# A change to a kernel

A Trainium2 kernel in Tile for eight cores. Each change is traced through the code before it is run; then its result is given, and at the end why.

## The inputs

From the reference program:

~~~python
kernel_name = 'mk_sandwich_d1_jaxref_r8_5503b9'
~~~

The reference program's inputs, by name, type and shape, before any split over the cores:

~~~text
L0_attn_inputs: bfloat16 [1, 2048, 512]
L0_attn_conv_w: bfloat16 [3, 512, 384]
L0_attn_conv_b: bfloat16 [384]
L0_attn_wq: bfloat16 [128, 16, 64]
L0_attn_bq: bfloat16 [16, 64]
L0_attn_wk: bfloat16 [128, 16, 64]
L0_attn_bk: bfloat16 [16, 64]
L0_attn_wv: bfloat16 [128, 16, 64]
L0_attn_bv: bfloat16 [16, 64]
L0_attn_wo: bfloat16 [16, 64, 128]
L0_attn_bo: bfloat16 [128]
L0_attn_proj_w: bfloat16 [128, 512]
L0_attn_proj_b: bfloat16 [512]
L0_ffn_W: bfloat16 [512, 512]
L0_ffn_b: bfloat16 [512]
L0_ffn_A: bfloat16 [8, 16, 512]
L0_ffn_B: bfloat16 [8, 512, 16]
L0_ffn_router_W: bfloat16 [8, 512]
L0_ffn_router_b: bfloat16 [8]
~~~

## The kernel

This version passes the check below.

~~~python
import numpy as np
import concourse.bass as bass
import concourse.tile as tile
from concourse import mybir
from concourse.libnrt import PhysicalAddress, get_dma_mask_from_physical, logical_to_physical_core_id
BF = mybir.dt.bfloat16
F32 = mybir.dt.float32
ALU = mybir.AluOpType
ACT = mybir.ActivationFunctionType
AX = mybir.AxisListType
N_CORES = 8
L, DM, W, H, DH = 2048, 512, 128, 16, 64
TOK = L // N_CORES
NEG = -8.0e9
EPS = 1e-5
Q_START, Q_END = 107, L - 1
GROUPS = [list(range(N_CORES))]
def input_shard_spec():
    return {}
def route(arm):
    rank = arm.logical % N_CORES
    first = arm.logical - rank
    me = arm.pa.phys
    to = []
    for r in range(N_CORES):
        ph = logical_to_physical_core_id(first + r, arm.node_id_4, trn_type="TRN2")
        pa = PhysicalAddress.from_phys(ph)
        to.append((pa.rid, pa.pnc, get_dma_mask_from_physical(me, ph), get_dma_mask_from_physical(ph, me)))
    return rank, to
def kernel(tc, ins, outs):
    nc = tc.nc
    out = outs[0]
    x_d = ins["L0_attn_inputs"]
    tab = np.zeros((N_CORES, 128, 4), np.float32)
    for r in range(N_CORES):
        for t in range(2):
            g = r * TOK + t * 128 + np.arange(128)
            tab[r, :, t] = ((g >= Q_START) & (g < Q_END)).astype(np.float32)
        tab[r, 0, 2] = float(r > 0)
        tab[r, 1, 2] = float(r < N_CORES - 1)
    tab_d = nc.inline_tensor(tab, name="masktab")
    ET = mybir.EngineType
    with (
        tc.sbuf_pool(name="sb", bufs=1) as sb,
        tc.sbuf_pool(name="wk", bufs=2) as wk,
        tc.sbuf_pool(name="pp", bufs=4) as ppool,
        tc.psum_pool(name="psc", bufs=4) as psc,
        tc.psum_pool(name="pso", bufs=2) as pso,
        tc.psum_pool(name="psm", bufs=2) as psm,
        tc.manual_schedule(engines={ET.PE, ET.DVE, ET.Activation, ET.Pool}),
    ):
        ident = sb.tile([128, 128], BF, name="ident")
        nc.gpsimd.memset(ident[:], 0.0)
        nc.gpsimd.affine_select(out=ident[:], in_=ident[:], compare_op=ALU.not_equal, fill=1.0,
                                base=0, pattern=[[-1, 128]], channel_multiplier=1)
        cw = sb.tile([128, 3, 4, 3 * W], BF, name="cw")
        cwv = ins["L0_attn_conv_w"].rearrange("k (c p) o -> p k c o", p=128)
        nc.scalar.dma_start(out=cw[:, 1], in_=cwv[:, 1])
        pid = nc.sync.partition_id()
        pid_a = nc.scalar.partition_id()
        xt = sb.tile([128, 2, DM], BF, name="xt")
        for t in range(2):
            nc.sync.dma_start(out=xt[:, t, :], in_=x_d[0, bass.ds(pid * TOK + t * 128, 128), :])
        xh = sb.tile([2, DM], BF, name="xh")
        nc.scalar.dma_start(out=xh[0:1, :], in_=x_d[0, bass.ds((pid_a * TOK + (L - 1)) % L, 1), :])
        nc.scalar.dma_start(out=xh[1:2, :], in_=x_d[0, bass.ds((pid_a * TOK + TOK) % L, 1), :])
        nc.sync.dma_start(out=cw[:, 0], in_=cwv[:, 0])
        nc.sync.dma_start(out=cw[:, 2], in_=cwv[:, 2])
        mt = sb.tile([128, 4], F32, name="mt")
        nc.sync.dma_start(out=mt[:], in_=tab_d[bass.ds(pid, 1), :, :].rearrange("o p c -> (o p) c"))
        rows = sb.tile([20, 128], BF, name="rows")
        nc.gpsimd.dma_start(out=rows[0:3, :], in_=ins["L0_attn_conv_b"].rearrange("(r c) -> r c", c=128))
        nc.gpsimd.dma_start(out=rows[3:11, :], in_=ins["L0_attn_bq"].rearrange("(j h) e -> j (h e)", h=2))
        nc.gpsimd.dma_start(out=rows[11:19, :], in_=ins["L0_attn_bk"].rearrange("(j h) e -> j (h e)", h=2))
        nc.gpsimd.dma_start(out=rows[19:20, :], in_=ins["L0_attn_bo"].rearrange("(r c) -> r c", c=128))
        wq = sb.tile([128, H * DH], BF, name="wq")
        wk_ = sb.tile([128, H * DH], BF, name="wk_")
        wv = sb.tile([128, H * DH], BF, name="wv")
        nc.gpsimd.dma_start(out=wq[:], in_=ins["L0_attn_wq"].rearrange("w h e -> w (h e)"))
        nc.gpsimd.dma_start(out=wk_[:], in_=ins["L0_attn_wk"].rearrange("w h e -> w (h e)"))
        pw = sb.tile([128, DM], BF, name="pw")
        nc.sync.dma_start(out=pw[:], in_=ins["L0_attn_proj_w"][:, :])
        brow = sb.tile([2, DM], BF, name="brow")
        nc.sync.dma_start(out=brow[0:1, :], in_=ins["L0_attn_proj_b"].rearrange("(r c) -> r c", r=1))
        nc.sync.dma_start(out=brow[1:2, :], in_=ins["L0_ffn_b"].rearrange("(r c) -> r c", r=1))
        nc.sync.dma_start(out=wv[:], in_=ins["L0_attn_wv"].rearrange("w h e -> w (h e)"))
        wo = sb.tile([128, 8, W], BF, name="wo")
        nc.sync.dma_start(out=wo[:].rearrange("p (g i) d -> p g (i d)", g=2),
                          in_=ins["L0_attn_wo"].rearrange("(g a) e d -> g (a e d)", g=2).rearrange("g (p f) -> p g f", p=128))
        bvT = sb.tile([128, 8], BF, name="bvT")
        nc.sync.dma_start(out=bvT[:].rearrange("p (g i) -> p g i", g=2),
                          in_=ins["L0_attn_bv"].rearrange("(g a) e -> g (a e)", g=2).rearrange("g (p i) -> p g i", p=128))
        wf = sb.tile([128, 4, DM], BF, name="wf")
        nc.sync.dma_start(out=wf[:], in_=ins["L0_ffn_W"].rearrange("(c p) d -> p c d", p=128))
        bfm = sb.tile([128, 8, 4, 16], BF, name="bfm")
        nc.sync.dma_start(out=bfm[:].rearrange("p e c r -> p e (c r)"), in_=ins["L0_ffn_B"].rearrange("e (p c) r -> p e (c r)", c=4))
        af = sb.tile([128, DM], BF, name="af")
        nc.sync.dma_start(out=af[:], in_=ins["L0_ffn_A"].rearrange("e r d -> (e r) d"))
        rw = sb.tile([8, DM], BF, name="rw")
        nc.sync.dma_start(out=rw[:], in_=ins["L0_ffn_router_W"][:, :])
        rb = sb.tile([128, 8], BF, name="rb")
        nc.sync.dma_start(out=rb[:], in_=ins["L0_ffn_router_b"].rearrange("(r c) -> r c", r=1).to_broadcast([128, 8]))
        warm = sb.tile([128, 512], BF, name="warm")
        nc.vector.memset(warm[:], 0.0)
        mhalf = sb.tile([128, 1], F32, name="mhalf")
        nc.vector.memset(mhalf[:], -0.5)
        mcol = sb.tile([128, 1], BF, name="mcol")
        nc.vector.memset(mcol[:], -1.0 / DM)
        junk = sb.tile([128, 6, DM], BF, name="junk")
        nc.scalar.activation(junk[0:1, 0, 0:1], mhalf[0:1, :], ACT.Exp)
        negmax = [sb.tile([128, 128], BF, name=f"negmax{u}") for u in range(4)]
        for u in range(4):
            nc.vector.memset(negmax[u][:], 0.0)
        def spin(n, w=512):
            wps = psm.tile([128, 512], F32, name="wps", tag="misc")
            for _ in range(n):
                nc.tensor.matmul(wps[:, 0:w], warm[:, 0:128], warm[:, 0:w], start=True, stop=True)
        spin(13)
        def rstd(ss, n, name):
            ve = wk.tile([n, 1], F32, name=name + "v")
            nc.gpsimd.tensor_scalar(ve[:], ss, 1.0 / DM, EPS, op0=ALU.mult, op1=ALU.add)
            r = wk.tile([n, 1], F32, name=name)
            nc.gpsimd.tensor_tensor(r[:], ve[:], mhalf[0:n, :], op=ALU.pow)
            return r
        xnT = sb.tile([128, 4, TOK + 2], BF, name="xnT")
        nmean, mvs, rs = [], [], []
        for t in range(2):
            st = wk.tile([128, 6], F32, name="st")
            nc.vector.bn_stats(st[:], xt[:, t, :])
            mv = sb.tile([128, 2], F32, name=f"mv{t}")
            nc.vector.bn_aggr(mv[:], st[:])
            mvs.append(mv)
            ve = wk.tile([128, 1], F32, name="ve")
            nc.vector.tensor_scalar_add(ve[:], mv[:, 1:2], EPS)
            r = wk.tile([128, 1], F32, name="r1")
            nc.gpsimd.tensor_tensor(r[:], ve[:], mhalf[:], op=ALU.pow)
            rs.append(r)
        hs1 = wk.tile([2, 1], F32, name="hs1")
        nc.scalar.activation(junk[0:2, 0, :], xh[:], ACT.Identity, scale=-1.0 / DM, accum_out=hs1[:])
        hs2 = wk.tile([2, 1], F32, name="hs2")
        nc.scalar.activation(junk[0:2, 1, :], xh[:], ACT.Square, bias=hs1[:], accum_out=hs2[:])
        rh = rstd(hs2[:], 2, "rh")
        rh2 = wk.tile([2, 1], F32, name="rh2")
        nc.gpsimd.tensor_tensor(rh2[:], rh[:], mt[0:2, 2:3], op=ALU.mult)
        for t in range(2):
            nm = sb.tile([128, 1], F32, name=f"nmean{t}")
            nc.gpsimd.tensor_scalar_mul(nm[:], mvs[t][:, 0:1], -1.0)
            nmean.append(nm)
        cmask = sb.tile([128, 4, 128], BF, name="cmask")
        nc.gpsimd.memset(cmask[:], 0.0)
        nc.gpsimd.affine_select(out=cmask[:], in_=cmask[:], compare_op=ALU.is_ge, fill=NEG,
                                base=0, pattern=[[0, 4], [-1, 128]], channel_multiplier=1)
        pwc = sb.tile([128, DM], BF, name="pwc")
        browc = sb.tile([2, DM], BF, name="browc")
        pms = sb.tile([128, 1], F32, name="pms")
        bms = sb.tile([2, 1], F32, name="bms")
        def proj_sums():
            nc.scalar.activation(junk[:, 2, :], pw[:], ACT.Identity, scale=-1.0 / DM, accum_out=pms[:])
            nc.scalar.activation(junk[0:2, 3, :], brow[:], ACT.Identity, scale=-1.0 / DM, accum_out=bms[:])
        def proj_centre():
            nc.vector.tensor_scalar_add(pwc[:], pw[:], pms[:])
            nc.vector.tensor_scalar_add(browc[:], brow[:], bms[:])
        cps = [psc.tile([128, TOK], F32, name=f"cps{o}", tag="sc") for o in range(3)]
        def conv_mid(t):
            ts = slice(t * 128, (t + 1) * 128)
            for o in range(3):
                for c in range(4):
                    nc.tensor.matmul(cps[o][:, ts], cw[:, 1, c, o * W:(o + 1) * W], xnT[:, c, 1 + t * 128:129 + t * 128],
                                     start=(t == 0 and c == 0), stop=False)
        def conv(k, o, first, last):
            for c in range(4):
                nc.tensor.matmul(cps[o][:], cw[:, k, c, o * W:(o + 1) * W], xnT[:, c, k:k + TOK],
                                 start=first and c == 0, stop=last and c == 3)
        for t in range(2):
            xn = wk.tile([128, DM], BF, name="xn")
            nc.vector.tensor_scalar(xn[:], xt[:, t, :], mvs[t][:, 0:1], rs[t][:], op0=ALU.subtract, op1=ALU.mult)
            tp = psm.tile([128, 4, 128], BF, name="tp", tag="misc")
            for c in range(4):
                nc.tensor.transpose(tp[:, c, :], xn[:, c * 128:(c + 1) * 128], ident[:])
            if t == 0:
                nc.scalar.copy(xnT[:, :, 1:129], tp[:])
            else:
                nc.vector.tensor_copy(xnT[:, :, 129:257], tp[:])
        conv_mid(0)
        conv_mid(1)
        xhn = wk.tile([2, DM], BF, name="xhn")
        nc.vector.tensor_scalar(xhn[:], xh[:], hs1[:], rh2[:], op0=ALU.add, op1=ALU.mult)
        tph = psm.tile([128, 4, 2], BF, name="tph", tag="misc")
        for c in range(4):
            nc.tensor.transpose(tph[:, c, :], xhn[:, c * 128:(c + 1) * 128], ident[0:2, 0:2])
        nc.vector.tensor_copy(xnT[:, :, 0:TOK + 2:TOK + 1], tph[:])
        cols = sb.tile([128, 20], F32, name="cols")
        tpb = psm.tile([128, 20], BF, name="tpb", tag="misc")
        nc.tensor.transpose(tpb[:], rows[:], ident[0:20, 0:20])
        nc.vector.tensor_copy(cols[:], tpb[:])
        proj_sums()
        proj_centre()
        for o in range(3):
            conv(0, o, False, False)
        qT, kT, vT = [sb.tile([128, TOK], BF, name=f"qkv{o}") for o in range(3)]
        conv(2, 0, False, True)
        nc.vector.tensor_scalar_add(qT[:], cps[0][:], cols[:, 0:1])
        conv(2, 1, False, True)
        nc.scalar.activation(kT[:], cps[1][:], ACT.Identity, bias=cols[:, 1:2])
        conv(2, 2, False, True)
        qh = sb.tile([128, 8, TOK], BF, name="qh")
        kh = sb.tile([128, 8, TOK], BF, name="kh")
        vh = sb.tile([128, 2, H, DH + 1], BF, name="vh")
        nc.gpsimd.memset(vh[:, :, :, DH:DH + 1], 1.0)
        hps = {}
        def heads(i, pool, tag):
            for w, wt, xT in (("q", wq, qT), ("k", wk_, kT)):
                ps = hps[w, i] = pool.tile([128, 2, TOK], F32, name="h" + w, tag=tag)
                for d in range(2):
                    j = 2 * i + d
                    nc.tensor.matmul(ps[:, d, :], wt[:, j * 128:(j + 1) * 128], xT[:], start=True, stop=True)
        def q_evac(i):
            nc.vector.tensor_tensor(qh[:, 2 * i:2 * i + 2, :], hps["q", i][:],
                                    cols[:, 3 + 2 * i:5 + 2 * i].unsqueeze(2).to_broadcast([128, 2, TOK]), op=ALU.add)
        def k_evac(i):
            for d in range(2):
                j = 2 * i + d
                nc.scalar.activation(kh[:, j, :], hps["k", i][:, d, :], ACT.Identity, bias=cols[:, 11 + j:12 + j])
        vps = {}
        def vheads(b, n, pool, tag):
            ps = vps[b, n] = pool.tile([128, 512], F32, name="vps", tag=tag)
            nc.tensor.matmul(ps[:], vT[:, b * 128:(b + 1) * 128], wv[:, n * 512:(n + 1) * 512], start=True, stop=True)
        def v_evac(b, n):
            ps = vps[b, n]
            nc.scalar.copy(vh[:, b, n * 8:n * 8 + 8, 0:DH], ps[:].rearrange("p (h e) -> p h e", e=DH))
        oT = sb.tile([128, 8, TOK], BF, name="oT")
        onat = [sb.tile([128, 8, 2, 64], BF, name=f"onat{b}") for b in range(2)]
        nmTs = [sb.tile([128, 128], BF, name=f"nmT{u}") for u in range(4)]
        sc_t, st_t, o_t, pts = {}, {}, {}, {}
        def scores(u):
            b, g = divmod(u, 2)
            bs = slice(b * 128, (b + 1) * 128)
            s2 = [psc.tile([128, 4, 128], F32, name=f"s{par}", tag="sc") for par in range(2)]
            for par in range(2):
                nc.tensor.matmul(s2[par][:], ident[:], cmask[:], start=True, stop=False)
            for i in range(4):
                for par in range(2):
                    hs = slice(par * 64, par * 64 + 64)
                    j = g * 4 + i
                    nc.tensor.matmul(s2[par][:, i, :], qh[hs, j, bs], kh[hs, j, bs], start=False, stop=(i == 3))
            sc_t[u] = s2
        def rowmax(u):
            for par in range(2):
                nc.vector.tensor_reduce(negmax[u][:, par * 64:par * 64 + 4], sc_t[u][par][:], axis=AX.X, op=ALU.max, negate=True)
        def maxT(u):
            tpm = psm.tile([128, 128], BF, name="tpm", tag="misc")
            nc.tensor.transpose(tpm[:], negmax[u][:], ident[:])
            nc.vector.tensor_copy(nmTs[u][:], tpm[:])
        def scoresT(u):
            b, g = divmod(u, 2)
            bs = slice(b * 128, (b + 1) * 128)
            s2 = [psc.tile([128, 4, 128], F32, name=f"t{par}", tag="sc") for par in range(2)]
            for i in range(4):
                for par in range(2):
                    hs = slice(par * 64, par * 64 + 64)
                    j = g * 4 + i
                    nc.tensor.matmul(s2[par][:, i, :], kh[hs, j, bs], qh[hs, j, bs], start=True, stop=False)
                    nc.tensor.matmul(s2[par][:, i, :], ident[hs, par * 64 + i:par * 64 + i + 1].to_broadcast([64, 128]), nmTs[u][hs, :],
                                     start=False, stop=True)
            st_t[u] = s2
        def expsel(u):
            for par in range(2):
                p = ppool.tile([128, 4, 128], BF, name="p")
                nc.scalar.activation(p[:], st_t[u][par][:], ACT.Exp, scale=0.125)
                nc.gpsimd.affine_select(out=p[:], in_=p[:], compare_op=ALU.is_ge, fill=0.0,
                                        base=0, pattern=[[0, 4], [1, 128]], channel_multiplier=-1)
                pts[u, par] = p
        def pv(u):
            b, g = divmod(u, 2)
            for par in range(2):
                p = pts[u, par]
                o = pso.tile([128, 4, 65], F32, name="o")
                for i in range(4):
                    h = 2 * (g * 4 + i) + par
                    nc.tensor.matmul(o[:, i, :], p[:, i, :], vh[:, b, h, :], start=True, stop=True)
                o_t[u, par] = o
        def norm(u):
            b, g = divmod(u, 2)
            for par in range(2):
                o = o_t[u, par]
                rec = wk.tile([128, 4], F32, name="rec")
                nc.vector.reciprocal(rec[:], o[:, :, 64])
                nc.vector.tensor_tensor(onat[b][:, g * 4:g * 4 + 4, par, :], o[:, :, 0:64], rec[:].unsqueeze(2).to_broadcast([128, 4, 64]), op=ALU.mult)
        to_t = {}
        def outT(u):
            b, g = divmod(u, 2)
            bs = slice(b * 128, (b + 1) * 128)
            tpo = psm.tile([128, 4, 128], BF, name="tpo", tag="misc")
            for i in range(4):
                nc.tensor.transpose(tpo[:, i, :], onat[b][:, g * 4:g * 4 + 4].rearrange("p j a (c i) -> p i (j a c)", i=4)[:, i, :], ident[:])
            to_t[u] = tpo
        def out_evac(u, eng):
            b, g = divmod(u, 2)
            (nc.scalar.copy if eng is nc.scalar else eng.tensor_copy)(oT[:, g * 4:g * 4 + 4, b * 128:(b + 1) * 128], to_t[u][:])
        fmn = sb.tile([128, 5], F32, name="fmn")
        wfT = sb.tile([128, 5, DM], BF, name="wfT")
        bfp = sb.tile([128, 4, 128], BF, name="bfp")
        def wsrc(dc, oc):
            return wf[:, oc, dc * 128:(dc + 1) * 128] if dc < 4 else bfp[:, oc, :]
        def ffn_means():
            ps = psm.tile([128, 5], F32, name="wmean", tag="misc")
            for dc in range(5):
                for oc in range(4):
                    nc.tensor.matmul(ps[:, dc:dc + 1], wsrc(dc, oc), mcol[:], start=(dc == 0 and oc == 0), stop=(dc == 4 and oc == 3))
            nc.vector.tensor_copy(fmn[:], ps[:])
        def ffn_prep(dc, eng):
            tp = psm.tile([128, 4, 128], BF, name="tpw", tag="misc")
            for oc in range(4):
                nc.tensor.transpose(tp[:, oc, :], wsrc(dc, oc), ident[:])
            dst = wfT[:, dc, :].rearrange("p (a b) -> p a b", a=4) if dc < 4 else wfT[:, dc, :].rearrange("p (b a) -> p a b", a=4)
            if eng is nc.scalar:
                nc.scalar.activation(dst, tp[:], ACT.Identity, bias=fmn[:, dc:dc + 1])
            else:
                nc.vector.tensor_scalar_add(dst, tp[:], fmn[:, dc:dc + 1])
        afT = sb.tile([128, 4, 128], BF, name="afT")
        rT = sb.tile([128, 4, 8], BF, name="rT")
        def ar_prep():
            tp = psm.tile([128, 4, 128], BF, name="tpa", tag="misc")
            for dc in range(4):
                nc.tensor.transpose(tp[:, dc, :], af[:, dc * 128:(dc + 1) * 128], ident[:])
            nc.scalar.copy(afT[:], tp[:])
            tp = psm.tile([128, 4, 8], BF, name="tpr", tag="misc")
            for c in range(4):
                nc.tensor.transpose(tp[:, c, :], rw[:, c * 128:(c + 1) * 128], ident[0:8, 0:8])
            nc.scalar.copy(rT[:], tp[:])
        bo2 = sb.tile([128, 1], F32, name="bo2")
        def bo_prep():
            bops = psm.tile([128, 1], F32, name="bops", tag="misc")
            for j in range(8):
                nc.tensor.matmul(bops[:], wo[:, j, :], bvT[:, j:j + 1], start=(j == 0), stop=(j == 7))
            nc.vector.tensor_tensor(bo2[:], bops[:], cols[:, 19:20], op=ALU.add)
        x1 = sb.tile([128, 2, DM], F32, name="x1")
        xn2T = sb.tile([128, 4, TOK], BF, name="xn2T")
        xn2s = [sb.tile([128, DM], BF, name=f"xn2_{b}") for b in range(2)]
        aTs = [sb.tile([128, 128], BF, name=f"aT{b}") for b in range(2)]
        sst = [[sb.tile([128, 1], F32, name=f"ss{b}{i}") for i in range(3)] for b in range(2)]
        ys, r_y, r_2 = {}, {}, {}
        def wo_mm(b):
            aps = psm.tile([128, 128], F32, name="aps", tag="misc")
            for j in range(8):
                nc.tensor.matmul(aps[:], wo[:, j, :], oT[:, j, b * 128:(b + 1) * 128], start=(j == 0), stop=(j == 7))
            nc.scalar.activation(aTs[b][:], aps[:], ACT.Identity, bias=bo2[:])
        def proj(b):
            ys[b] = psc.tile([128, DM], F32, name="yps", tag="sc")
            nc.tensor.matmul(ys[b][:], ident[0:2, 0:1].to_broadcast([2, 128]), browc[:], start=True, stop=False)
            nc.tensor.matmul(ys[b][:], aTs[b][:], pwc[:], start=False, stop=True)
            nc.scalar.activation(junk[:, b, :], ys[b][:], ACT.Square, accum_out=sst[b][0][:])
        def y_norm(b):
            r = rstd(sst[b][0][:], 128, f"ry{b}")
            nc.vector.scalar_tensor_tensor(x1[:, b, :], ys[b][:], r[:], xt[:, b, :], op0=ALU.mult, op1=ALU.add)
        def x1_sq(b):
            nc.scalar.activation(junk[:, 2 + b, :], x1[:, b, :], ACT.Square, bias=nmean[b][:], accum_out=sst[b][1][:])
        def x1_norm(b):
            r2 = rstd(sst[b][1][:], 128, f"r2{b}")
            nc.vector.tensor_scalar(xn2s[b][:], x1[:, b, :], nmean[b][:], r2[:], op0=ALU.add, op1=ALU.mult)
        def xn2_T(b, eng):
            tp = psm.tile([128, 4, 128], BF, name="tpx", tag="misc")
            for c in range(4):
                nc.tensor.transpose(tp[:, c, :], xn2s[b][:, c * 128:(c + 1) * 128], ident[:])
            (nc.scalar.copy if eng is nc.scalar else eng.tensor_copy)(xn2T[:, :, b * 128:(b + 1) * 128], tp[:])
        fps = {}
        def base(b):
            fps[b] = psc.tile([128, DM], F32, name="fps", tag="sc")
            nc.tensor.matmul(fps[b][:], ident[0:2, 1:2].to_broadcast([2, 128]), browc[:], start=True, stop=False)
            for c in range(4):
                nc.tensor.matmul(fps[b][:], xn2T[:, c, b * 128:(b + 1) * 128], wfT[:, c, :], start=False, stop=False)
        rb8 = sb.tile([128, 8], F32, name="rb8")
        mtb = sb.tile([128, 2], BF, name="mtb")
        onehot = sb.tile([128, 8], F32, name="onehot")
        def late_consts():
            nc.gpsimd.tensor_copy(bfp[:].rearrange("p c (e r) -> p e c r", r=16), bfm[:])
            nc.gpsimd.tensor_scalar_mul(rb8[:], rb[:], 1.0 / N_CORES)
            nc.gpsimd.tensor_copy(mtb[:], mt[:, 0:2])
            nc.gpsimd.memset(onehot[:], 2.0)
            nc.gpsimd.affine_select(out=onehot[:], in_=onehot[:], compare_op=ALU.is_ge, fill=0.0,
                                    base=0, pattern=[[-16, 8]], channel_multiplier=1)
            nc.gpsimd.affine_select(out=onehot[:], in_=onehot[:], compare_op=ALU.is_ge, fill=0.0,
                                    base=15, pattern=[[16, 8]], channel_multiplier=-1)
        for i in range(3):
            heads(i, *((psc, "sc"), (psc, "sc"), (pso, "o"))[i])
            q_evac(i)
            k_evac(i)
        scores(0)
        rowmax(0)
        heads(3, pso, "o")
        q_evac(3)
        k_evac(3)
        maxT(0)
        scores(1)
        rowmax(1)
        nc.scalar.activation(vT[:], cps[2][:], ACT.Identity, bias=cols[:, 2:3])
        vheads(0, 0, pso, "o")
        v_evac(0, 0)
        scoresT(0)
        expsel(0)
        vheads(0, 1, pso, "o")
        v_evac(0, 1)
        maxT(1)
        scores(2)
        rowmax(2)
        pv(0)
        scoresT(1)
        expsel(1)
        maxT(2)
        norm(0)
        scores(3)
        rowmax(3)
        vheads(1, 0, psm, "misc")
        v_evac(1, 0)
        pv(1)
        scoresT(2)
        expsel(2)
        maxT(3)
        norm(1)
        vheads(1, 1, psm, "misc")
        v_evac(1, 1)
        pv(2)
        scoresT(3)
        outT(0)
        out_evac(0, nc.scalar)
        expsel(3)
        norm(2)
        outT(1)
        out_evac(1, nc.scalar)
        bo_prep()
        late_consts()
        wo_mm(0)
        pv(3)
        norm(3)
        proj(0)
        outT(2)
        out_evac(2, nc.scalar)
        outT(3)
        out_evac(3, nc.vector)
        ffn_means()
        y_norm(0)
        wo_mm(1)
        ffn_prep(1, nc.vector)
        x1_sq(0)
        proj(1)
        ffn_prep(0, nc.scalar)
        x1_norm(0)
        y_norm(1)
        ffn_prep(2, nc.vector)
        xn2_T(0, nc.scalar)
        x1_sq(1)
        ffn_prep(3, nc.scalar)
        ffn_prep(4, nc.vector)
        ar_prep()
        base(0)
        x1_norm(1)
        mps = pso.tile([128, 4], F32, name="mps", tag="o")
        for b in range(2):
            for c in range(4):
                nc.tensor.matmul(mps[:, c:c + 1], xn2s[b][:, c * 128:(c + 1) * 128], mtb[:, b:b + 1], start=(b == 0 and c == 0), stop=(b == 1 and c == 3))
        mq = sb.tile([128, 2, 4], BF, name="mq")
        nc.vector.tensor_copy(mq[:, 0, :], mps[:])
        nc.vector.tensor_tensor(mq[:, 1, :], mps[:], mq[:, 0, :], op=ALU.subtract)
        lps = pso.tile([128, 8], F32, name="lps", tag="o")
        for hl in range(2):
            for c in range(4):
                nc.tensor.matmul(lps[:], mq[:, hl, c:c + 1].to_broadcast([128, 128]), rT[:, c, :],
                                 start=(hl == 0 and c == 0), stop=(hl == 1 and c == 3))
        mine = sb.tile([128, 8], F32, name="mine")
        nc.vector.scalar_tensor_tensor(mine[:], lps[:], 1.0 / (Q_END - Q_START), rb8[:], op0=ALU.mult, op1=ALU.add)
        every = sb.tile([128, 8, 8], F32, name="every")
        allo = [sb.tile([128, 8, DM], BF, name=f"allo{b}") for b in range(2)]
        fin = [sb.tile([128, DM], BF, name=f"fin{b}") for b in range(2)]
        ov = out[0].rearrange("(r t p) d -> t p r d", r=8, t=2)
        with tc.collective(replica_groups=GROUPS, shared_outs=[every[:], allo[0][:], allo[1][:]], sems=3) as cc:
            recv = cc.sems[0]
            cc.remote_dma_broadcast_einops(every[:], mine[:], remote_sem=recv, repeat="R p f -> S p R f")
            cc.wait_inc(recv, 16, acquire=[every[:]])
            xn2_T(1, nc.scalar)
            tps = psm.tile([128, TOK], F32, name="tps", tag="misc")
            for c in range(4):
                nc.tensor.matmul(tps[:], afT[:, c, :], xn2T[:, c, :], start=(c == 0), stop=(c == 3))
            base(1)
            lg = sb.tile([128, 8], F32, name="lg")
            nc.vector.tensor_reduce(lg[:], every[:].rearrange("p r e -> p e r"), axis=AX.X, op=ALU.add)
            nm = sb.tile([128, 1], F32, name="nm")
            nc.vector.tensor_reduce(nm[:], lg[:], axis=AX.X, op=ALU.max, negate=True)
            ex = sb.tile([128, 8], F32, name="ex")
            sm = sb.tile([128, 1], F32, name="sm")
            nc.scalar.activation(ex[:], lg[:], ACT.Exp, bias=nm[:], accum_out=sm[:])
            ex2 = sb.tile([128, 8], F32, name="ex2")
            num = sb.tile([128, 1], F32, name="num")
            nc.vector.scalar_tensor_tensor(ex2[:], ex[:], 1.0, onehot[:], op0=ALU.mult, op1=ALU.mult, accum_out=num[:])
            rsm = sb.tile([128, 1], F32, name="rsm")
            nc.vector.reciprocal(rsm[:], sm[:])
            ts = sb.tile([128, TOK], BF, name="ts")
            for b in range(2):
                bs = slice(b * 128, (b + 1) * 128)
                nc.vector.tensor_scalar(ts[:, bs], tps[:, bs], num[:], rsm[:], op0=ALU.mult, op1=ALU.mult)
            for b in range(2):
                bs = slice(b * 128, (b + 1) * 128)
                f = fps[b]
                nc.tensor.matmul(f[:], ts[:, bs], wfT[:, 4, :], start=False, stop=True)
                nc.scalar.activation(junk[:, 4 + b, :], f[:], ACT.Square, accum_out=sst[b][2][:])
                r = rstd(sst[b][2][:], 128, f"rf{b}")
                nc.vector.scalar_tensor_tensor(fin[b][:], f[:], r[:], x1[:, b, :], op0=ALU.mult, op1=ALU.add)
            for arm in tc.SwitchCoreId([ET.Pool, ET.SP, ET.Activation], n=256):
                rank, to = route(arm)
                if rank == 0:
                    n = sum(t[3].bit_count() for t in to[1:])
                    for b in range(2):
                        eng = (nc.sync, nc.scalar)[b]
                        eng.dma_start(out=ov[b, :, 0, :], in_=fin[b][:])
                    for b in range(2):
                        eng = (nc.sync, nc.scalar)[b]
                        cc.wait_inc(cc.sems[1 + b], n, acquire=[allo[b][:]])
                        eng.dma_start(out=ov[b, :, 1:8, :], in_=allo[b][:, 1:8, :])
                else:
                    rid, pnc, mask, _ = to[0]
                    for b in range(2):
                        cc.remote_dma(allo[b][:, rank, :], fin[b][:], remote_sem=cc.sems[1 + b], pid=pnc, routing_id=rid, dma_engine_mask=mask)
~~~

## The check

Each version is built for the chip and then run in the instruction-level simulator with its race detector on. The run must end, and the outputs must be finite and agree with the reference within bounds. A version can fail by a data race, a semaphore race, a deadlock, NaN or inf, wrong values, a read of memory that it has not written, or a refusal by the build. The simulator fills memory that was never written with NaN and refuses most reads of bytes that still belong to an earlier tile. Tile gives a tile its slot at its first write; tiles of one tag take their slots in the order in which the code first writes them, while other ready work may be reordered; a deadlock over slots is found when the kernel is built.

## Change 1, to the kernel above

~~~diff
--- before.py
+++ after.py
@@ -46,7 +46,8 @@
         tc.sbuf_pool(name="pp", bufs=4) as ppool,
         tc.psum_pool(name="psc", bufs=4) as psc,
         tc.psum_pool(name="pso", bufs=2) as pso,
-        tc.psum_pool(name="psm", bufs=2) as psm,
+        tc.psum_pool(name="psm", bufs=3) as psm,
+        tc.psum_pool(name="psx", bufs=1) as psx,
         tc.manual_schedule(engines={ET.PE, ET.DVE, ET.Activation, ET.Pool}),
     ):
         ident = sb.tile([128, 128], BF, name="ident")
@@ -111,11 +112,11 @@
         negmax = [sb.tile([128, 128], BF, name=f"negmax{u}") for u in range(4)]
         for u in range(4):
             nc.vector.memset(negmax[u][:], 0.0)
-        def spin(n, w=512):
-            wps = psm.tile([128, 512], F32, name="wps", tag="misc")
+        wps = psx.tile([128, 256], F32, name="wps")
+        def spin(n):
             for _ in range(n):
-                nc.tensor.matmul(wps[:, 0:w], warm[:, 0:128], warm[:, 0:w], start=True, stop=True)
-        spin(13)
+                nc.tensor.matmul(wps[:], warm[:, 0:128], warm[:, 0:256], start=True, stop=True)
+        spin(26)
         def rstd(ss, n, name):
             ve = wk.tile([n, 1], F32, name=name + "v")
             nc.gpsimd.tensor_scalar(ve[:], ss, 1.0 / DM, EPS, op0=ALU.mult, op1=ALU.add)
@@ -123,14 +124,15 @@
             nc.gpsimd.tensor_tensor(r[:], ve[:], mhalf[0:n, :], op=ALU.pow)
             return r
         xnT = sb.tile([128, 4, TOK + 2], BF, name="xnT")
-        nmean, mvs, rs = [], [], []
+        nmean, mvs, rs, vxs = [], [], [], []
         for t in range(2):
             st = wk.tile([128, 6], F32, name="st")
             nc.vector.bn_stats(st[:], xt[:, t, :])
             mv = sb.tile([128, 2], F32, name=f"mv{t}")
             nc.vector.bn_aggr(mv[:], st[:])
             mvs.append(mv)
-            ve = wk.tile([128, 1], F32, name="ve")
+            ve = sb.tile([128, 1], F32, name=f"ve{t}")
+            vxs.append(ve)
             nc.vector.tensor_scalar_add(ve[:], mv[:, 1:2], EPS)
             r = wk.tile([128, 1], F32, name="r1")
             nc.gpsimd.tensor_tensor(r[:], ve[:], mhalf[:], op=ALU.pow)
@@ -203,6 +205,7 @@
         conv(2, 1, False, True)
         nc.scalar.activation(kT[:], cps[1][:], ACT.Identity, bias=cols[:, 1:2])
         conv(2, 2, False, True)
+        nc.scalar.activation(vT[:], cps[2][:], ACT.Identity, bias=cols[:, 2:3])
         qh = sb.tile([128, 8, TOK], BF, name="qh")
         kh = sb.tile([128, 8, TOK], BF, name="kh")
         vh = sb.tile([128, 2, H, DH + 1], BF, name="vh")
@@ -217,21 +220,24 @@
         def q_evac(i):
             nc.vector.tensor_tensor(qh[:, 2 * i:2 * i + 2, :], hps["q", i][:],
                                     cols[:, 3 + 2 * i:5 + 2 * i].unsqueeze(2).to_broadcast([128, 2, TOK]), op=ALU.add)
-        def k_evac(i):
+        def k_evac(i, eng1):
             for d in range(2):
                 j = 2 * i + d
-                nc.scalar.activation(kh[:, j, :], hps["k", i][:, d, :], ACT.Identity, bias=cols[:, 11 + j:12 + j])
+                if d == 0 or eng1 is nc.scalar:
+                    nc.scalar.activation(kh[:, j, :], hps["k", i][:, d, :], ACT.Identity, bias=cols[:, 11 + j:12 + j])
+                else:
+                    nc.vector.tensor_scalar_add(kh[:, j, :], hps["k", i][:, d, :], cols[:, 11 + j:12 + j])
         vps = {}
-        def vheads(b, n, pool, tag):
-            ps = vps[b, n] = pool.tile([128, 512], F32, name="vps", tag=tag)
-            nc.tensor.matmul(ps[:], vT[:, b * 128:(b + 1) * 128], wv[:, n * 512:(n + 1) * 512], start=True, stop=True)
-        def v_evac(b, n):
-            ps = vps[b, n]
-            nc.scalar.copy(vh[:, b, n * 8:n * 8 + 8, 0:DH], ps[:].rearrange("p (h e) -> p h e", e=DH))
+        def vheads(b, n, pool, tag, w):
+            ps = vps[b, n] = pool.tile([128, w], F32, name="vps", tag=tag)
+            nc.tensor.matmul(ps[:], vT[:, b * 128:(b + 1) * 128], wv[:, n * w:(n + 1) * w], start=True, stop=True)
+        def v_evac(b, n, w):
+            hn = w // DH
+            nc.scalar.copy(vh[:, b, n * hn:n * hn + hn, 0:DH], vps[b, n][:].rearrange("p (h e) -> p h e", e=DH))
         oT = sb.tile([128, 8, TOK], BF, name="oT")
         onat = [sb.tile([128, 8, 2, 64], BF, name=f"onat{b}") for b in range(2)]
         nmTs = [sb.tile([128, 128], BF, name=f"nmT{u}") for u in range(4)]
-        sc_t, st_t, o_t, pts = {}, {}, {}, {}
+        sc_t, nm_t, st_t, o_t, pts = {}, {}, {}, {}, {}
         def scores(u):
             b, g = divmod(u, 2)
             bs = slice(b * 128, (b + 1) * 128)
@@ -244,13 +250,13 @@
                     j = g * 4 + i
                     nc.tensor.matmul(s2[par][:, i, :], qh[hs, j, bs], kh[hs, j, bs], start=False, stop=(i == 3))
             sc_t[u] = s2
-        def rowmax(u):
-            for par in range(2):
-                nc.vector.tensor_reduce(negmax[u][:, par * 64:par * 64 + 4], sc_t[u][par][:], axis=AX.X, op=ALU.max, negate=True)
+        def rowmax(u, par):
+            nc.vector.tensor_reduce(negmax[u][:, par * 64:par * 64 + 4], sc_t[u][par][:], axis=AX.X, op=ALU.max, negate=True)
         def maxT(u):
-            tpm = psm.tile([128, 128], BF, name="tpm", tag="misc")
+            tpm = nm_t[u] = psm.tile([128, 128], BF, name="tpm", tag="misc")
             nc.tensor.transpose(tpm[:], negmax[u][:], ident[:])
-            nc.vector.tensor_copy(nmTs[u][:], tpm[:])
+        def max_evac(u):
+            nc.vector.tensor_copy(nmTs[u][:], nm_t[u][:])
         def scoresT(u):
             b, g = divmod(u, 2)
             bs = slice(b * 128, (b + 1) * 128)
@@ -339,25 +345,41 @@
         xn2s = [sb.tile([128, DM], BF, name=f"xn2_{b}") for b in range(2)]
         aTs = [sb.tile([128, 128], BF, name=f"aT{b}") for b in range(2)]
         sst = [[sb.tile([128, 1], F32, name=f"ss{b}{i}") for i in range(3)] for b in range(2)]
-        ys, r_y, r_2 = {}, {}, {}
+        ys, r_y, r_2, ap_t = {}, {}, {}, {}
         def wo_mm(b):
             aps = psm.tile([128, 128], F32, name="aps", tag="misc")
             for j in range(8):
                 nc.tensor.matmul(aps[:], wo[:, j, :], oT[:, j, b * 128:(b + 1) * 128], start=(j == 0), stop=(j == 7))
+            ap_t[b] = aps
+        def a_evac(b):
+            aps = ap_t[b]
             nc.scalar.activation(aTs[b][:], aps[:], ACT.Identity, bias=bo2[:])
-        def proj(b):
+        def proj_bias(b):
             ys[b] = psc.tile([128, DM], F32, name="yps", tag="sc")
             nc.tensor.matmul(ys[b][:], ident[0:2, 0:1].to_broadcast([2, 128]), browc[:], start=True, stop=False)
+        def proj(b):
             nc.tensor.matmul(ys[b][:], aTs[b][:], pwc[:], start=False, stop=True)
+        def y_moments(b):
             nc.scalar.activation(junk[:, b, :], ys[b][:], ACT.Square, accum_out=sst[b][0][:])
+            nc.vector.scalar_tensor_tensor(junk[:, 2 + b, :], ys[b][:], 2.0 / DM, xt[:, b, :], op0=ALU.mult, op1=ALU.mult,
+                                           accum_out=sst[b][1][:])
+        def y_rstd(b):
+            vy = sb.tile([128, 1], F32, name=f"vy{b}")
+            nc.gpsimd.tensor_scalar(vy[:], sst[b][0][:], 1.0 / DM, EPS, op0=ALU.mult, op1=ALU.add)
+            r = r_y[b] = sb.tile([128, 1], F32, name=f"ry{b}")
+            nc.gpsimd.tensor_tensor(r[:], vy[:], mhalf[:], op=ALU.pow)
+            v1 = sb.tile([128, 1], F32, name=f"v1{b}")
+            nc.gpsimd.tensor_scalar(v1[:], vy[:], -EPS, r[:], op0=ALU.add, op1=ALU.mult)
+            v2 = sb.tile([128, 1], F32, name=f"v2{b}")
+            nc.gpsimd.tensor_scalar(v2[:], v1[:], sst[b][1][:], r[:], op0=ALU.add, op1=ALU.mult)
+            v3 = sb.tile([128, 1], F32, name=f"v3{b}")
+            nc.gpsimd.tensor_tensor(v3[:], v2[:], vxs[b][:], op=ALU.add)
+            r2 = r_2[b] = sb.tile([128, 1], F32, name=f"r2{b}")
+            nc.gpsimd.tensor_tensor(r2[:], v3[:], mhalf[:], op=ALU.pow)
         def y_norm(b):
-            r = rstd(sst[b][0][:], 128, f"ry{b}")
-            nc.vector.scalar_tensor_tensor(x1[:, b, :], ys[b][:], r[:], xt[:, b, :], op0=ALU.mult, op1=ALU.add)
-        def x1_sq(b):
-            nc.scalar.activation(junk[:, 2 + b, :], x1[:, b, :], ACT.Square, bias=nmean[b][:], accum_out=sst[b][1][:])
+            nc.vector.scalar_tensor_tensor(x1[:, b, :], ys[b][:], r_y[b][:], xt[:, b, :], op0=ALU.mult, op1=ALU.add)
         def x1_norm(b):
-            r2 = rstd(sst[b][1][:], 128, f"r2{b}")
-            nc.vector.tensor_scalar(xn2s[b][:], x1[:, b, :], nmean[b][:], r2[:], op0=ALU.add, op1=ALU.mult)
+            nc.vector.tensor_scalar(xn2s[b][:], x1[:, b, :], nmean[b][:], r_2[b][:], op0=ALU.add, op1=ALU.mult)
         def xn2_T(b, eng):
             tp = psm.tile([128, 4, 128], BF, name="tpx", tag="misc")
             for c in range(4):
@@ -381,98 +403,110 @@
                                     base=0, pattern=[[-16, 8]], channel_multiplier=1)
             nc.gpsimd.affine_select(out=onehot[:], in_=onehot[:], compare_op=ALU.is_ge, fill=0.0,
                                     base=15, pattern=[[16, 8]], channel_multiplier=-1)
-        for i in range(3):
-            heads(i, *((psc, "sc"), (psc, "sc"), (pso, "o"))[i])
+        for i in range(4):
+            heads(i, *((psc, "sc"), (psc, "sc"), (pso, "o"), (psc, "sc"))[i])
             q_evac(i)
-            k_evac(i)
+            k_evac(i, nc.scalar if i < 3 else nc.vector)
+        late_consts()
         scores(0)
-        rowmax(0)
-        heads(3, pso, "o")
-        q_evac(3)
-        k_evac(3)
+        scores(1)
+        vheads(0, 0, pso, "o", 512)
+        v_evac(0, 0, 512)
+        rowmax(0, 0)
+        rowmax(0, 1)
         maxT(0)
-        scores(1)
-        rowmax(1)
-        nc.scalar.activation(vT[:], cps[2][:], ACT.Identity, bias=cols[:, 2:3])
-        vheads(0, 0, pso, "o")
-        v_evac(0, 0)
+        vheads(0, 1, pso, "o", 512)
+        v_evac(0, 1, 512)
+        rowmax(1, 0)
+        max_evac(0)
+        rowmax(1, 1)
         scoresT(0)
         expsel(0)
-        vheads(0, 1, pso, "o")
-        v_evac(0, 1)
         maxT(1)
+        max_evac(1)
         scores(2)
-        rowmax(2)
-        pv(0)
+        for n in range(2):
+            vheads(1, n, psm, "misc", 256)
+            v_evac(1, n, 256)
+        rowmax(2, 0)
+        rowmax(2, 1)
         scoresT(1)
         expsel(1)
+        pv(0)
         maxT(2)
+        max_evac(2)
         norm(0)
         scores(3)
-        rowmax(3)
-        vheads(1, 0, psm, "misc")
-        v_evac(1, 0)
-        pv(1)
+        for n in range(2, 4):
+            vheads(1, n, psm, "misc", 256)
+            v_evac(1, n, 256)
+        rowmax(3, 0)
+        rowmax(3, 1)
         scoresT(2)
         expsel(2)
+        pv(1)
         maxT(3)
+        max_evac(3)
         norm(1)
-        vheads(1, 1, psm, "misc")
-        v_evac(1, 1)
-        pv(2)
-        scoresT(3)
+        ffn_means()
         outT(0)
         out_evac(0, nc.scalar)
+        scoresT(3)
         expsel(3)
+        pv(2)
         norm(2)
+        bo_prep()
+        ffn_prep(0, nc.vector)
         outT(1)
         out_evac(1, nc.scalar)
-        bo_prep()
-        late_consts()
         wo_mm(0)
+        a_evac(0)
+        proj_bias(0)
+        proj_bias(1)
+        ffn_prep(1, nc.vector)
+        spin(3)
         pv(3)
         norm(3)
-        proj(0)
         outT(2)
         out_evac(2, nc.scalar)
+        proj(0)
         outT(3)
         out_evac(3, nc.vector)
-        ffn_means()
+        y_moments(0)
+        y_rstd(0)
+        spin(2)
+        wo_mm(1)
+        a_evac(1)
+        ffn_prep(2, nc.scalar)
+        proj(1)
         y_norm(0)
-        wo_mm(1)
-        ffn_prep(1, nc.vector)
-        x1_sq(0)
-        proj(1)
-        ffn_prep(0, nc.scalar)
+        y_moments(1)
+        y_rstd(1)
+        ffn_prep(3, nc.scalar)
+        ar_prep()
         x1_norm(0)
+        ffn_prep(4, nc.scalar)
+        xn2_T(0, nc.scalar)
         y_norm(1)
-        ffn_prep(2, nc.vector)
-        xn2_T(0, nc.scalar)
-        x1_sq(1)
-        ffn_prep(3, nc.scalar)
-        ffn_prep(4, nc.vector)
-        ar_prep()
+        spin(3)
         base(0)
         x1_norm(1)
         mps = pso.tile([128, 4], F32, name="mps", tag="o")
         for b in range(2):
             for c in range(4):
                 nc.tensor.matmul(mps[:, c:c + 1], xn2s[b][:, c * 128:(c + 1) * 128], mtb[:, b:b + 1], start=(b == 0 and c == 0), stop=(b == 1 and c == 3))
-        mq = sb.tile([128, 2, 4], BF, name="mq")
-        nc.vector.tensor_copy(mq[:, 0, :], mps[:])
-        nc.vector.tensor_tensor(mq[:, 1, :], mps[:], mq[:, 0, :], op=ALU.subtract)
+        mq = sb.tile([128, 4], BF, name="mq")
+        nc.vector.tensor_copy(mq[:], mps[:])
         lps = pso.tile([128, 8], F32, name="lps", tag="o")
-        for hl in range(2):
-            for c in range(4):
-                nc.tensor.matmul(lps[:], mq[:, hl, c:c + 1].to_broadcast([128, 128]), rT[:, c, :],
-                                 start=(hl == 0 and c == 0), stop=(hl == 1 and c == 3))
+        for c in range(4):
+            nc.tensor.matmul(lps[:], mq[:, c:c + 1].to_broadcast([128, 128]), rT[:, c, :], start=(c == 0), stop=(c == 3))
         mine = sb.tile([128, 8], F32, name="mine")
         nc.vector.scalar_tensor_tensor(mine[:], lps[:], 1.0 / (Q_END - Q_START), rb8[:], op0=ALU.mult, op1=ALU.add)
         every = sb.tile([128, 8, 8], F32, name="every")
         allo = [sb.tile([128, 8, DM], BF, name=f"allo{b}") for b in range(2)]
         fin = [sb.tile([128, DM], BF, name=f"fin{b}") for b in range(2)]
         ov = out[0].rearrange("(r t p) d -> t p r d", r=8, t=2)
-        with tc.collective(replica_groups=GROUPS, shared_outs=[every[:], allo[0][:], allo[1][:]], sems=3) as cc:
+        with tc.collective(replica_groups=GROUPS, shared_outs=[every[:], allo[0][:], allo[1][:]], sems=7) as cc:
             recv = cc.sems[0]
             cc.remote_dma_broadcast_einops(every[:], mine[:], remote_sem=recv, repeat="R p f -> S p R f")
             cc.wait_inc(recv, 16, acquire=[every[:]])
@@ -507,15 +541,33 @@
             for arm in tc.SwitchCoreId([ET.Pool, ET.SP, ET.Activation], n=256):
                 rank, to = route(arm)
                 if rank == 0:
-                    n = sum(t[3].bit_count() for t in to[1:])
+                    near = [r for r in range(1, N_CORES) if to[r][3].bit_count() == 16]
+                    far = [r for r in range(1, N_CORES) if r not in near]
+                    engs = (nc.sync, nc.scalar)
                     for b in range(2):
-                        eng = (nc.sync, nc.scalar)[b]
-                        eng.dma_start(out=ov[b, :, 0, :], in_=fin[b][:])
+                        engs[b].dma_start(out=ov[b, :, 0, :], in_=fin[b][:])
+                    def store(eng, k, ranks, b, cs):
+                        if not ranks:
+                            return
+                        cc.wait_inc(cc.sems[k], sum(to[r][3].bit_count() for r in ranks), acquire=[allo[b][:, r, cs] for r in ranks])
+                        i = 0
+                        while i < len(ranks):
+                            j = i
+                            while j + 1 < len(ranks) and ranks[j + 1] == ranks[j] + 1:
+                                j += 1
+                            rs_ = slice(ranks[i], ranks[j] + 1)
+                            eng.dma_start(out=ov[b, :, rs_, cs], in_=allo[b][:, rs_, cs])
+                            i = j + 1
                     for b in range(2):
-                        eng = (nc.sync, nc.scalar)[b]
-                        cc.wait_inc(cc.sems[1 + b], n, acquire=[allo[b][:]])
-                        eng.dma_start(out=ov[b, :, 1:8, :], in_=allo[b][:, 1:8, :])
+                        store(engs[b], 1 + b, near, b, slice(0, DM))
+                    for q in range(4):
+                        store(engs[q % 2], 3 + q, far, q // 2, slice(q % 2 * 256, q % 2 * 256 + 256))
                 else:
                     rid, pnc, mask, _ = to[0]
                     for b in range(2):
-                        cc.remote_dma(allo[b][:, rank, :], fin[b][:], remote_sem=cc.sems[1 + b], pid=pnc, routing_id=rid, dma_engine_mask=mask)
+                        if mask.bit_count() == 16:
+                            cc.remote_dma(allo[b][:, rank, :], fin[b][:], remote_sem=cc.sems[1 + b], pid=pnc, routing_id=rid, dma_engine_mask=mask)
+                        else:
+                            for h in range(2):
+                                cs = slice(h * 256, h * 256 + 256)
+                                cc.remote_dma(allo[b][:, rank, cs], fin[b][:, cs], remote_sem=cc.sems[3 + 2 * b + h], pid=pnc, routing_id=rid, dma_engine_mask=mask)
~~~

### Trace

1. Hunks in order.
   - Pools: `psm` goes from 2 to 3 buffers, and a new PSUM pool `psx` has one.
   - Spin: `wps` becomes one [128, 256] F32 tile in `psx`, and `spin(26)` replaces `spin(13)`.
   - `ve` moves to per-t tiles in `sb`, kept in `vxs`.
   - The `vT` evacuation moves up to follow the last conv.
   - `k_evac` gains an engine for d=1.
   - `vheads`/`v_evac` gain a width.
   - `rowmax` is split by `par`, and `maxT` is split into transpose and `max_evac`.
   - `wo_mm` and `proj` are split. `y_moments` and `y_rstd` replace `x1_sq` and the second `rstd`.
   - The main sequence is reordered. `heads(3)` uses tag "sc", and three later spins are added.
   - `mq` loses its low part.
   - The collective has 7 semaphores, and far cores send halves.

2. PSUM space. `psc` has one tag "sc" and 4 buffers. `pso` has tag "o" and 2. Before the change `psm` had tag "misc" and 2. At one bank each that is 4+2+2 = 8, exactly the 8 banks of 2 KiB per partition that the Trainium skill's PSUM page gives.
   After the change the count is 4+2+3+1 = 10 slots.

3. Question: can the smaller tiles make ten slots fit? The largest "misc" tile is now 1 KiB. `vps` is [128, 256] F32, so 1024 bytes. The `tp` tiles are 4·128·2 = 1024. `tps` is 256·4 = 1024. `wps` in `psx` is also 1024.
   In raw bytes: psc 4·2048 = 8192, pso 2·2048 = 4096 (`hq` and 512-wide `vps`), psm 3·1024 = 3072, psx 1024. The total is 16384, exactly the partition.
   So the code fits only if a 1 KiB tile costs 1 KiB. Tile's stated rule is that a PSUM tile is padded to one bank, and that two live tiles never share a bank. Under that rule the sum is 10·2048 = 20480 against 16384, and the pools do not fit. The halved widths in `vheads` and `spin` do not help under the padding.

4. Question: if packing were allowed, would shared banks harm the sums? `spin` issues `start=True`, which clears bits over the whole bank. The "misc" accumulation groups (`wo_mm`, `bo_prep`, `ffn_means`, `tps`) each issue their matmuls contiguously on TensorE, and no spin falls inside one. Sums would survive. A TensorE write beside a VectorE read of a neighbouring tile in the same bank would still need an order across tiles, which the printed lines do not show.

5. "sc" slots, by hand. `cps0..2` take 0,1,2. heads(0) takes 3 and 0, and heads(1) takes 1 and 2, the latter freed by the early `vT` evacuation. heads(3) takes 3 and 0. scores(0) takes 1,2 and scores(1) takes 3,0. scoresT(0) takes 1,2 after `rowmax(0,·)`. scores(2) takes 3,0 after `rowmax(1,·)`. T1 takes 1,2 after exp(0), scores(3) takes 3,0, T2 takes 1,2 and T3 takes 3,0.
   `proj_bias(0)` and `proj_bias(1)` take 1,2 after exp(2), and base(0) and base(1) take 3,0. Each releasing reader precedes its waiter on its own queue, so no cycle appears.

6. "o" slots. heads(2) takes both, then vheads(0,0) and (0,1) after `q_evac(2)` and `k_evac(2)`, then pv(0) after both `v_evac`s. pv(1) waits for norm(0), which VectorE reaches before `rowmax(3,0)`. pv(3) waits for norm(2), and `mps` for norm(3). This closes.
   The "p" tag has 4 buffers: expsel(2) needs pv(0), which TensorE issues before scoresT(2); expsel(3) needs pv(1), issued before scoresT(3).

7. Early readers. `ffn_means` reads `bfp` through `wsrc(4, oc)`. Its writer is `late_consts`, now called before `scores(0)`, and it reads `bfm`, `rb` and `mt`, all loaded by DMA above. `base(b)` reads `browc`, written in `proj_centre`. `proj(1)` comes after `a_evac(1)` on `aTs[1]`. `wo_mm(0)` follows out_evac(0) and out_evac(1). No unwritten read is seen.

8. `y_rstd` arithmetic. `vy` = Σy²/DM + EPS and `r` = vy^-0.5. `v1` = (vy−EPS)·r. `v2` = (v1 + 2Σxy/DM)·r = r²·var y + 2r·cov. The use of raw x is exact because `pwc` and `browc` are centred, so y has zero mean apart from rounding. `v3` adds `vxs`, which is var x + EPS. That is the variance of x1 plus EPS. `vxs[b]` is a distinct named tile, so the value persists.

9. Operands. `y_rstd` runs on GpSimd with SBUF tiles only. `scalar_tensor_tensor` in `y_moments` reads one PSUM tensor (`ys[b]`) and one SBUF tensor (`xt`), within the one-PSUM-input limit of the PSUM page of the Trainium skill. ScalarE and VectorE both read `ys[b]`; Tile serialises a same-bank pair within one tensor. The two writes go to different `junk` rows, and `accum_out` is F32.

10. `mq` in bf16 alone gives the mean about 2^-9 relative rounding before the router product. Softmax probabilities move slightly, so a bound violation is not indicated.

11. Collective. The sender uses `3 + 2 * b + h`, and the receiver's q gives b = q//2, h = q%2 and semaphore 3+q, so they match. The near count is Σ of 16 on semaphores 1 and 2. Far cores add their mask's bit count once to each of 3..6, and rank 0 waits for that sum. The mask tested by the sender, `to[0][2]`, has the same source and target as rank 0's `to[r][3]`. Consecutive ranks are grouped by the inner while loop, and every rank from 1 to 7 is stored once. An empty list returns before any wait. No double-met wait is found.

12. Weighing. Order, slots, moments and semaphore counts hold. The one conflict is step 3: ten bank-padded slots against eight banks, met at the build on every schedule. The doubt against it is that the byte total lands exactly on 16 KiB, which would fit if tiles were packed by size. The stated padding decides for a refusal for lack of PSUM space. Failing that, the most exposed access is the shared-bank pair of step 4.

Verdict before the run: the build refuses it (chance of passing: 40 in 100).

### Result

The version was refused by the build.

~~~text
ValueError: Not enough space for pool "psm" with 6 kb per partition, max_allocated=0 in MemoryType.PSUM. There was 2 banks left
Pool allocated at kernel.py:61
~~~

## Trying a fix

Step 3 found this: psc's four and pso's two banks leave the message's 2 of 8, while psm's bufs=3 asks 6 kb, three padded banks; psx would ask another. The repair must bring the demand down by two banks; here psm returns to two, with wps sharing "misc".

~~~diff
--- before.py
+++ after.py
@@ -47,6 +47,5 @@
         tc.psum_pool(name="psc", bufs=4) as psc,
         tc.psum_pool(name="pso", bufs=2) as pso,
-        tc.psum_pool(name="psm", bufs=3) as psm,
-        tc.psum_pool(name="psx", bufs=1) as psx,
+        tc.psum_pool(name="psm", bufs=2) as psm,
         tc.manual_schedule(engines={ET.PE, ET.DVE, ET.Activation, ET.Pool}),
     ):
@@ -113,6 +112,6 @@
         for u in range(4):
             nc.vector.memset(negmax[u][:], 0.0)
-        wps = psx.tile([128, 256], F32, name="wps")
         def spin(n):
+            wps = psm.tile([128, 256], F32, name="wps", tag="misc")
             for _ in range(n):
                 nc.tensor.matmul(wps[:], warm[:, 0:128], warm[:, 0:256], start=True, stop=True)
~~~

The pools total 4+2+2 = 8 banks. The new risk is a cycle over two "misc" slots, but the last read of each such tile is issued before the next "misc" tile is written, the spins included, so slots always free. Reordered "sc", "o" and "p" slots also close in code order. What remains is a fault the refusal hid: the y_rstd moments, the single bf16 mq, or the seven semaphores with their per-arm counts. Chance of passing: 84 in 100.

The patched version passed the check.

The run confirms that eight banks hold the pools, that the "misc" slots close, and that no feared second fault fails the check; it was not run on a chip. The patch cures the overflow by lowering the demand. It gives up the third "misc" buffer and the bank kept apart for `spin`, so each spin takes a "misc" slot again. The moments, `mq` and semaphores passed together, none tested alone. "sc" and "o" keep every slot, for the patch leaves both pools as they were. "o" needs both of its slots: with one slot the second tile of `pv(0)` would wait for `norm(0)`, which VectorE reaches only after `max_evac(2)`, and that needs `maxT(2)`, issued on TensorE after `pv(0)`.

## Why change 1 failed

The deciding rule is Tile's: every PSUM tile is padded to one bank, and PSUM has 8 banks of 2 KiB per partition, as the Trainium skill's PSUM page gives. Buffers are therefore counted in whole banks, and a tile of up to 2 KiB per partition costs one. Before the change `psm` at `bufs=2`, with `wps` inside tag "misc", kept the pools at exactly 8.

On a chip. The build refuses this version, so no program exists and nothing reaches a chip.

The trace in hindsight. The verdict was right, and by the real cause; steps 2 and 3 decided it. The refusal settles the doubt left open in steps 3, 4 and 12, whether 1 KiB tiles could be packed by size: a tile costs a bank, so the shared-bank pair of step 4 does not arise. The 40 per cent chance of passing was high for a rule the trace had already stated.

The refused build ran nothing that steps 5 to 11 cover. The patched version keeps the reordered sequence, the moments, `mq` and the semaphore code of the change, and it passed.

To carry over. When a change adds a PSUM pool or raises `bufs`, count slots over all pools that are open together, and over their tags, at one 2 KiB bank for each tile of up to 2 KiB per partition, against 8. Halving a tile's width below a bank saves nothing under Tile's padding.
